# A change to a kernel

A Trainium2 kernel in raw Bass. Each change is traced through the code before it is run; then its result is given, and at the end why.

## The inputs

From the reference program:

~~~python
kernel_name = 'mk_adaln_d2_jaxref_r8_cc6af1'
~~~

The reference program's inputs, by name, type and shape:

~~~text
L0_attn_x: float32 [16, 256, 128]
L0_attn_Wq: float32 [128, 128]
L0_attn_Wk: float32 [128, 64]
L0_attn_Wv: float32 [128, 64]
L0_attn_Wo: float32 [128, 128]
L0_attn_head_scales: float32 [8]
L0_attn_head_dirs: float32 [8, 3]
L0_ffn_ln1_w: float32 [128]
L0_ffn_ln2_w: float32 [128]
L0_ffn_Wq: float32 [128, 128]
L0_ffn_Wk: float32 [128, 32]
L0_ffn_Wv: float32 [128, 32]
L0_ffn_Wo: float32 [128, 128]
L0_ffn_Wr: float32 [128, 8]
L0_ffn_Wg: float32 [8, 128, 256]
L0_ffn_Wu: float32 [8, 128, 256]
L0_ffn_Wd: float32 [8, 256, 128]
L0_c: float32 [16, 128]
L0_wmod: float32 [128, 768]
L1_attn_Wq: float32 [128, 128]
L1_attn_Wk: float32 [128, 128]
L1_attn_Wv: float32 [128, 128]
L1_attn_Wo: float32 [128, 128]
L1_ffn_Wr: float32 [128, 8]
L1_ffn_W1: float32 [8, 128, 512]
L1_ffn_W2: float32 [8, 512, 128]
L1_c: float32 [16, 128]
L1_wmod: float32 [128, 768]
~~~

## The kernel

This version passes the check below. Parts that the changes do not touch are left out, as marked.

~~~python
from contextlib import ExitStack
import numpy as np
import concourse.bass as bass
from concourse import mybir
ALU = mybir.AluOpType
ACT = mybir.ActivationFunctionType
F32 = mybir.dt.float32
F32R = mybir.dt.float32r
BF16 = mybir.dt.bfloat16
I32 = mybir.dt.int32
AX_X = mybir.AxisListType.X
P = 128
D = 128
S = 256
NB = 16
# ... lines 16 to 21 stand in the diff
E0, F0 = 8, 256
E1, F1 = 8, 512
CAP = TOKENS // E1
RING = 4
class Attn:
    def __init__(self, index, layer, mod, heads, kv, causal, window, scale):
        self.index = index
        self.layer = layer
        self.mod = mod
        self.parts = (1, 3, 4)[index]
        self.gates = ((0,), (2,), (0, 3))[index]
        self.heads = heads
        self.hd = D // heads
        self.kv = kv
        self.causal = causal
        self.window = window
# ... lines 38 to 42 left out
        self.pairs = heads // 2
        self.first = NB * index
    def q_cols(self):
        return 384 if self.causal else 512
# ... lines 47 to 51 left out
GROUPS = 4
HEADS_BEFORE = [0, NB * 8, NB * 24]
# ... lines 54 to 63 left out
def square_constants():
    a = np.arange(P)
    row, col = a[:, None], a[None, :]
    causal = np.where(col > row, MASKED, 0.0)
    window = np.where((col < 4) | (col >= row + 1), 0.0, MASKED)
    return np.stack([np.eye(P), causal, window, causal.T, window.T, row < col, np.ones((P, P))], 1).astype(np.float32)
def select_constants():
    out = np.zeros((P, 3, 4, GROUPS, P), np.float32)
    for c in CFGS:
        for g in range(GROUPS):
            for j in range(c.per_group):
                head = g * c.per_group + j
                kv = head // (c.heads // c.kv)
                for d in range(c.hd):
                    for slot, (qp, kp) in enumerate(((0, 0), (0, 1), (1, 0))):
# ... lines 79 to 82 left out
def max_place_constant():
    out = np.zeros((P, 2, GROUPS, P), np.float32)
    for c in CFGS[0:2]:
        for h in range(c.heads):
# ... lines 87 to 105 left out
def adaln_two_layers(nc, a, out):
    with ExitStack() as ctx:
        def sb(name, shape, dt=F32):
            return ctx.enter_context(nc.sbuf_tensor(name, shape, dt))
        def psum(name, shape, dt=F32):
            return ctx.enter_context(nc.psum_tensor(name, shape, dt))
        def sem(name):
            return ctx.enter_context(nc.semaphore(name))
        ps_max = psum("ps_max", [P, 2, 512])
# ... lines 115 to 118 left out
        work = (ps_work[:], ps_four[:, 3, :])
        x_all = sb("x_all", [P, NB * BLK, D])
        res_all = sb("res_all", [P, NB * BLK, D])
        res_words = res_all[:].rearrange("p a d -> p (a d)")
        squares = res_words[:, 0:7 * P].rearrange("p (n m) -> p n m", n=7)
# ... lines 124 to 130 stand in the diff
        max_place = sb("max_place", [P, 2, GROUPS, P], F32R)
        strips = sb("strips", [P, 2, 1 + 4 * 17])
        mod_t = sb("mod_t", [P, 2, 2, NB])
        expert_c = sb("expert_c", [P, 6, 8])
        half_neg = sb("half_neg", [P, 2])
        eps = sb("eps", [P, 2])
        one = sb("one", [P, 1])
# ... lines 138 to 157 left out
        mod = sb("mod", [P, RING, 4, D])
# ... lines 159 to 171 left out
        rope_a, rope_b = rope_ab[:, 0], rope_ab[:, 1]
        split = sb("split", [P, 2, 2, S], F32R)
        q_st = sb("q_st", [P, RING, GROUPS, S], F32R)
        k_st = sb("k_st", [P, RING, GROUPS, S], F32R)
# ... lines 176 to 182 stand in the diff
        o_strips = attn_f32[:, 2]
        recip = sb("recip", [P, 2, BLK * 16])
        o_both = sb("o_both", [P, 2, 2, S])
        o_tok = o_both[:, 0].rearrange("p a (k d) -> p a k d", d=D)
# ... lines 187 to 200 left out
        rt = mod[:].rearrange("p r a d -> p (r a d)").rearrange("p (n k e) -> p n k e", n=8, e=8)
# ... lines 202 to 231 left out
        pro_dve = sem("pro_dve")
# ... lines 233 to 262 left out
        k_mm = sem("k_mm")
        k_rope = sem("k_rope")
        k_sum = sem("k_sum")
        k_lo = sem("k_lo")
        v_mm = sem("v_mm")
# ... lines 268 to 276 stand in the diff
        exp_mm = sem("exp_mm")
        exp_done = sem("exp_done")
        values_mm = sem("values_mm")
        strips_out = sem("strips_out")
        combined = sem("combined")
# ... lines 282 to 332 left out
        X = a["L0_attn_x"].rearrange("b (k p) d -> p (b k) d", p=P)
        OUT = out.rearrange("b (k p) d -> p (b k) d", p=P)
        place_stage = res_words[:, 11 * P:11 * P + 2 * GROUPS * P]
        first_loads = [
            (ident, a["squares"][:, 0, :]), (c_rows[:, 0, :], a["L0_c"]), (c_rows[:, 1, :], a["L1_c"]),
# ... lines 338 to 342 left out
            (rope[:], a["rope"]), (strips[:], a["strips"]), (squares, a["squares"]),
# ... lines 344 to 356 left out
        ]
        def n_of(c, b):
            return b + c.first
        PREP = ["stat", "mod", "xhat", "sq", "hn", "ht", "q", "k", "qd", "v", "sel0", "sel1", "sel2", "sel3"]
        POST = ["combine", "ot", "y"]
# ... lines 362 to 368 stand in the diff
        def prep_names(c):
            return [n for n in PREP if n in order(c)]
        def post_names(c):
            return [n for n in order(c) if n in POST + ROUTE]
        NO_PE = ["stat", "xhat", "sq", "hn", "rstat", "rmul"]
# ... lines 374 to 377 left out
        def slots(c, with_post, with_prep, with_next):
            names = order(c)
            early = 3 * c.heads // 4
            table = [([], [], []) for _ in range(c.heads)]
            if with_next:
                for h in range(c.heads):
# ... lines 384 to 389 stand in the diff
        def opening(c):
            names = prep_names(c)
            return [(name, range(j * c.heads // len(names), (j + 1) * c.heads // len(names)))
                    for j, name in enumerate(names)]
        def walk(c, b, r, post, prep, maxima, names):
# ... lines 395 to 401 left out
        def at_least(eng, semaphore, value):
            if not isinstance(value, int) or value > 0:
                eng.wait_ge(semaphore, value)
        def n_of(c, b):
            return b + c.first
        def pairs_until(c, b):
            if isinstance(b, int) and b < 0:
# ... lines 409 to 419 left out
        def heads_until(c, b):
            if isinstance(b, int) and b < 0:
                return HEADS_BEFORE[c.index]
            return (b + 1) * c.heads + HEADS_BEFORE[c.index]
# ... lines 424 to 426 left out
        def flags(b):
            if not isinstance(b, int):
# ... lines 429 to 465 left out
        def pool_moe(pool):
            def chunk(t, s):
                pool.wait_ge(moe_gated, t + 1)
                xs = x_all[:, bass.ds(t * 4, 4), :]
                nc.gpsimd.tensor_tensor(xs, xs, moe_y[:, s], ALU.add).then_inc(moe_done, 1)
# ... lines 471 to 521 left out
        def dve_prologue(dve):
            nc.vector.memset(dir_rows[:], 0.0).then_inc(pro_dve, 1)
            dve.wait_ge(loads, 16 * len(first_loads))
            dve.wait_ge(pro_dve, 1)
            nc.vector.tensor_tensor(dir_rows[:, 0, :].rearrange("p (h e) -> p h e", e=16)[:, :, 0:3],
                                    ident[0:8, 0:8].unsqueeze(2).to_broadcast([8, 8, 3]),
                                    dirs[:, 0:3].unsqueeze(1).to_broadcast([8, 8, 3]), ALU.mult).then_inc(pro_dve, 1)
            dve.wait_ge(pro_dve, 2)
            nc.vector.tensor_scalar(dir_rows[:, 1, :], dir_rows[:, 0, :], dirs[:, 3:4], None,
                                    ALU.mult).then_inc(pro_dve, 1)
            dve.wait_ge(pro_act, 1)
            e = rt[:, 0, 0:2 * NB // 8, :].rearrange("p a b -> p (a b)")
            nc.vector.tensor_scalar(e, e, 1.0, None, ALU.add).then_inc(pro_dve, 1)
            dve.wait_ge(pro_dve, 4)
            nc.vector.reciprocal(e, e).then_inc(pro_dve, 1)
            dve.wait_ge(pro_dve, 5)
            nc.vector.tensor_tensor(silu_c[:].rearrange("p l b -> p (l b)"), ps_work[:, 0:2 * NB], e,
                                    ALU.mult).then_inc(pro_dve, 1)
            dve.wait_ge(pro_dve, 6)
            dve.wait_ge(pro_pe, 2)
            nc.vector.scalar_tensor_tensor(dir_mix[:], ident, 0.25, ps_work[:, P:2 * P], ALU.mult,
                                           ALU.add).then_inc(pro_dve, 1)
            dve.wait_ge(pro_pe, 3)
            both = ps_work[:, 0:4 * NB].rearrange("p (l k b) -> p l k b", l=2, k=2)
# ... lines 546 to 551 stand in the diff
            def link(ins):
                chain[0] += 1
                ins.then_inc(rt_chain, 1)
                dve.wait_ge(rt_chain, chain[0])
            shape = [P, NB * BLK, 8]
# ... lines 557 to 559 left out
            def first_of(prob, best, hot):
                link(nc.vector.tensor_reduce(best, prob, AX_X, ALU.max))
                link(nc.vector.tensor_tensor(rt[:, 3], prob, wide(best), ALU.is_equal))
                link(nc.vector.tensor_tensor(rt[:, 3], rt[:, 3], index_down, ALU.mult))
                link(nc.vector.tensor_reduce(rt1[:, 5, :], rt[:, 3], AX_X, ALU.max))
                link(nc.vector.tensor_tensor(hot, rt[:, 3], wide(rt1[:, 5, :]), ALU.is_equal))
            dve.wait_ge(rt_logit, (layer + 1) * NB)
            link(nc.vector.tensor_reduce(rt1[:, 0, :], logits[:], AX_X, ALU.max))
            nc.vector.tensor_tensor(rt[:, 0], logits[:], wide(rt1[:, 0, :]), ALU.subtract).then_inc(rt_diff, 1)
            dve.wait_ge(rt_exp, layer + 1)
            link(nc.vector.tensor_reduce(rt1[:, 1, :], rt[:, 1], AX_X, ALU.add))
# ... lines 571 to 573 left out
            if layer == 0:
                link(nc.vector.scalar_tensor_tensor(rt[:, 4], rt[:, 2], -2.0, rt[:, 1], ALU.mult, ALU.add))
                first_of(rt[:, 4], rt1[:, 4, :], rt[:, 5])
                link(nc.vector.tensor_tensor(rt[:, 2], rt[:, 2], rt[:, 5], ALU.add))
                link(nc.vector.tensor_tensor(rt[:, 2], rt[:, 2], rt[:, 1], ALU.mult))
                link(nc.vector.tensor_reduce(rt1[:, 6, :], rt[:, 2], AX_X, ALU.add))
# ... lines 580 to 585 left out
            earlier = ps_max[:, 0, 0:n * 8].rearrange("p (k e) -> p k e", e=8)
            counts = ps_max[:, 1, 0:n * 8].rearrange("p (k e) -> p k e", e=8)
            link(nc.vector.tensor_copy(rt[:, 3], counts))
            src, dst = 3, 4
            shift = 1
            while shift < n:
                link(nc.vector.tensor_copy(rt[:, dst, 0:shift], rt[:, src, 0:shift]))
                link(nc.vector.tensor_tensor(rt[:, dst, shift:], rt[:, src, shift:], rt[:, src, 0:n - shift], ALU.add))
                src, dst = dst, src
                shift *= 2
            link(nc.vector.tensor_tensor(rt[:, src], rt[:, src], counts, ALU.subtract))
            link(nc.vector.tensor_tensor(rt[:, src], rt[:, src], earlier, ALU.add))
            link(nc.vector.tensor_tensor(rt[:, src], rt[:, src], rt[:, 2], ALU.mult))
            link(nc.vector.tensor_reduce(rt1[:, 6, :], rt[:, src], AX_X, ALU.add))
            link(nc.vector.tensor_tensor(rt[:, 5], rt[:, 2], expert_c[:, 1:2, :].to_broadcast(shape), ALU.mult))
            link(nc.vector.tensor_reduce(rt1[:, 7, :], rt[:, 5], AX_X, ALU.add))
            token = expert_c[:, 2:6, :].rearrange("p a b -> p (a b)")
            link(nc.vector.tensor_scalar(rt1[:, 8, :], rt1[:, 6, :], float(CAP), None, ALU.is_lt))
            link(nc.vector.tensor_tensor(rt1[:, 7, :], rt1[:, 7, :], rt1[:, 6, :], ALU.add))
            link(nc.vector.tensor_tensor(rt1[:, 9, :], rt1[:, 7, :], token, ALU.subtract))
            link(nc.vector.tensor_tensor(rt1[:, 9, :], rt1[:, 9, :], rt1[:, 8, :], ALU.mult))
            link(nc.vector.tensor_tensor(slot_put[:], rt1[:, 9, :], token, ALU.add))
            link(nc.vector.tensor_tensor(slot_get[:], rt1[:, 7, :], rt1[:, 8, :], ALU.mult))
            nc.vector.tensor_tensor(rt1[:, 3, :], rt1[:, 3, :], rt1[:, 8, :], ALU.mult).then_inc(routed, 1)
        def dve_moe(dve):
            dve_route(dve, 0)
            def chunk(t, s):
                last = t * 2 * E0
                def unit(u):
                    n = t * 2 * E0 + u
                    dve.wait_ge(tanh_done, n + 1)
                    nc.vector.scalar_tensor_tensor(gated[:, u % 2, :], tanh_g[:, u % 2, :], 1.0,
                                                   ps_four[:, 2 * (u % 2), :], ALU.add, ALU.mult).then_inc(gated_done, 1)
# ... lines 619 to 622 left out
                def accumulate(e):
# ... lines 624 to 629 left out
                    for k in range(4):
                        y = ps_max[:, e % 2, k * D:(k + 1) * D]
                        if e == 0:
                            ins = nc.vector.tensor_scalar(acc[:, k, :], y, weight_t[:, k, e:e + 1], None, ALU.mult)
                        else:
                            ins = nc.vector.scalar_tensor_tensor(acc[:, k, :], y, weight_t[:, k, e:e + 1],
                                                                 acc[:, k, :], ALU.mult, ALU.add)
                    ins.then_inc(acc_done, 1)
# ... lines 638 to 647 left out
                nc.vector.tensor_tensor(moe_y[:, s], acc[:], res_all[:, bass.ds(t * 4, 4), :], ALU.add
# ... lines 649 to 653 left out
                for k in range(2):
                    ins = nc.vector.tensor_tensor(moe_y[:, s, 2 * k:2 * k + 2, :], moe_y[:, s, 2 * k:2 * k + 2, :],
                                                  gates_all[:, bass.ds(t * 2 + k, 1), :].to_broadcast([P, BLK, D]),
                                                  ALU.mult)
                ins.then_inc(moe_gated, 1)
# ... lines 659 to 663 left out
        def dve_route1(dve):
            dve_route(dve, 1)
            def expert(e, s):
                dve.wait_ge(ffn_mm, e + 1)
                if not isinstance(e, int) or e >= 2:
                    dve.wait_ge(ffn_store[s], 8 * (e - s))
                nc.vector.tensor_copy(y_rows[:, s].rearrange("p k d -> p (k d)"), ps_max[:, s, :]).then_inc(ffn_out, 1)
# ... lines 671 to 676 left out
            for b in range(NB):
# ... lines 678 to 684 left out
                nc.vector.tensor_tensor(xs, xs, y_all[:, b * BLK:(b + 1) * BLK, :], ALU.add).then_inc(final_done, 1)
        def pe_prologue(pe):
# ... lines 687 to 691 left out
            pe.wait_ge(pro_dve, 6)
            nc.tensor.matmul(ps_work[:, P:2 * P], dir_rows[:, 0, :], dir_rows[:, 1, :], start=True, stop=True
                             ).then_inc(pro_pe, 1)
            pe.wait_ge(pro_dve, 7)
            for layer in range(2):
                for k in range(2):
                    last = nc.tensor.matmul(ps_work[:, (2 * layer + k) * NB:(2 * layer + k + 1) * NB],
# ... lines 699 to 705 stand in the diff
            def chunk(t):
                x_t = ht_all[:, bass.ds(t * 512, 512)]
                def up(u):
                    n = t * 2 * E0 + u
                    e, f = u // 2, u % 2
                    at_least(pe, act_done, n - 1)
                    for i, w in enumerate((wg, wu)):
# ... lines 713 to 715 left out
                def down(u):
# ... lines 717 to 721 left out
                    for k in range(4):
                        last = nc.tensor.matmul(ps_max[:, e % 2, k * D:(k + 1) * D], act_t[:, f, k * P:(k + 1) * P],
                                                wd[:, e, f, :], start=(f == 0 and k == 0), stop=(f == 1),
                                                skip_group_check=True)
# ... lines 726 to 734 left out
        def pe_route1(pe):
            pe.wait_ge(rt_onehot, 1)
            pe.wait_ge(max_done, HEADS_BEFORE[2] + NB * CFGS[2].heads)
            hot = one_hot[:].rearrange("p k e -> p (k e)")
            n = NB * BLK * 8
            nc.tensor.matmul(ps_max[:, 0, 0:n], upper_ones[:, 0, :], hot, start=True, stop=True)
            nc.tensor.matmul(ps_max[:, 1, 0:n], upper_ones[:, 1, :], hot, start=True, stop=True).then_inc(rt_rank_mm, 1)
            def expert(e, s):
# ... lines 743 to 754 left out
                for k in range(4):
                    for f in range(F1 // P):
                        last = nc.tensor.matmul(ps_max[:, s, k * D:(k + 1) * D], hid_t[:, s, f, k * P:(k + 1) * P],
# ... lines 758 to 766 left out
        def _(sp):
# ... lines 768 to 770 left out
            for dst, src in first_loads[0:5]:
                sp.dma_start(dst, src).then_inc(loads, 16)
            sp.dma_start(x_all[:, 0:k, :], X[:, 0:k, :]).then_inc(x_first, 16)
            for dst, src in first_loads[5:]:
                sp.dma_start(dst, src).then_inc(loads, 16)
# ... lines 776 to 778 left out
            for dst, src in late_loads:
                sp.dma_start(dst, src).then_inc(loads_late, 16)
# ... lines 781 to 791 left out
        def _(pool):
            def ones_column(c):
                if c.index > 0:
                    pool.wait_ge(values_mm, HEADS_BEFORE[c.index])
                v = v_all[:, 0:RING * BLK * c.kv * (c.hd + 1)].rearrange("p (n e) -> p n e", e=c.hd + 1)
                nc.gpsimd.memset(v[:, :, c.hd:c.hd + 1], 1.0).then_inc(ones_ready, 1)
            nc.gpsimd.memset(zeros, 0.0).then_inc(zeros_ready, 1)
            nc.gpsimd.memset(half_neg[:], -0.5)
            nc.gpsimd.memset(eps[:], LN_EPS)
            nc.gpsimd.memset(one[:], 1.0)
            ones_column(CFGS[0])
# ... lines 803 to 809 stand in the diff
                    src = w[:, 0, :].rearrange("p (h e) -> p h e", e=c.hd)
                    dst = w[:, 1, :].rearrange("p (h e) -> p h e", e=c.hd)
                    if c.layer == 0:
                        nc.gpsimd.tensor_copy(dst[:, :, 0:half], src[:, :, half:])
                        last = nc.gpsimd.tensor_copy(dst[:, :, half:], src[:, :, 0:half])
                    else:
                        nc.gpsimd.tensor_copy(dst[:, :, 0:half], src[:, :, 1::2])
                        last = nc.gpsimd.tensor_copy(dst[:, :, half:], src[:, :, 0::2])
# ... lines 818 to 820 left out
            def prep(c, b, r, name):
                n, r2 = n_of(c, b), r % 2
                if name == "stat":
                    pool.wait_ge(mv_done, n + 1)
                    nc.gpsimd.tensor_tensor(var_eps[:, r2, :], mean_var[:, r2, :, 1], eps[:], ALU.add
# ... lines 826 to 829 left out
                if name == "mod" and c.index > 0:
                    pool.wait_ge(mod_out, n + 1)
                    scale = mod[:, r, c.index, :]
                    nc.gpsimd.tensor_tensor(scale, scale, one[:].to_broadcast([P, D]), ALU.add).then_inc(mod_scale, 1)
                if c.index == 1:
                    if name == "xhat":
                        pool.wait_ge(h_mul, n - NB + 1)
                        nc.gpsimd.tensor_tensor(h_tok[:, r], h_tok[:, r],
                                                mod[:, r, 0:1, :].to_broadcast([P, BLK, D]), ALU.add
                                                ).then_inc(h_done, 1)
                    if name == "sq":
                        pool.wait_ge(ssq_done, n - NB + 1)
                        nc.gpsimd.tensor_tensor(ssq_eps[:, r2, :], ssq[:, r2, :], eps[:], ALU.add
# ... lines 843 to 846 left out
                if name in ("q", "k"):
# ... lines 848 to 853 left out
                    if c.index > 0 or i == 1:
                        nc.gpsimd.tensor_tensor(split[0:m, i, 0, :], rope_a[0:m, i, :], rope_b[0:m, i, :], ALU.add)
                        nc.gpsimd.tensor_tensor(rope_a[0:m, i, :], rope_a[0:m, i, :], rope_b[0:m, i, :],
                                                ALU.add).then_inc(sum_done, 1)
# ... lines 858 to 860 left out
                    else:
                        nc.gpsimd.tensor_tensor(rope_a[0:m, i, :], rope_a[0:m, i, :], rope_b[0:m, i, :],
                                                ALU.add).then_inc(sum_done, 1)
            def post(c, b, r, name):
                if name == "y" and c.index != 1:
                    pool.wait_ge(y_out, n_of(c, b) + 1)
                    xs = x_all[:, bass.ds(b * BLK, BLK), :]
                    nc.gpsimd.tensor_tensor(xs, xs, y_tok[:, r % 2], ALU.add).then_inc(x_done, 1)
                if name == "rstat":
                    m, r2 = routed_before(c, b), r % 2
                    if c.index == 1:
                        pool.wait_ge(rt_ssq, b + 1)
                        nc.gpsimd.tensor_tensor(var_eps_rt[:, r2, :], ssq_rt[:, r2, :], eps[:], ALU.add
                                                ).then_inc(rt_var, 1)
                    else:
                        pool.wait_ge(rt_mv, b + 1)
                        nc.gpsimd.tensor_tensor(var_eps_rt[:, r2, :], mean_var_rt[:, r2, :, 1], var_eps_rt[:, r2, :],
                                                ALU.add).then_inc(rt_var, 1)
# ... lines 879 to 881 left out
                if name == "rmul" and c.index == 2:
                    pool.wait_ge(rt_mul, routed_before(c, b) + 1)
                    nc.gpsimd.tensor_tensor(hn_rt[:, r % 2], hn_rt[:, r % 2],
                                            mod[:, r, 1:2, :].to_broadcast([P, BLK, D]), ALU.add).then_inc(rt_h, 1)
            def maxima(c, b, r, name):
                pass
            def start(c):
# ... lines 889 to 893 left out
                if c.index == 0:
                    pool.wait_ge(loads_late, 16 * len(late_loads))
                    nc.gpsimd.tensor_copy(upper_ones[:], squares[:, 5:7, :]).then_inc(ones_ready, 1)
# ... lines 897 to 910 left out
        def _(act):
            act_prologue(act)
            def load_select(c):
                at_least(act, sel_mm, 4 * c.first)
                act.wait_ge(sel_load, 16 * (c.index + 1))
                nc.scalar.copy(select[:].rearrange("p b g m -> p (b g m)"), stage).then_inc(select_ready, 1)
            def prep(c, b, r, name):
                n, r2 = n_of(c, b), r % 2
                if name == "mod":
# ... lines 920 to 923 left out
                    nc.scalar.copy(mod[:, r, 0:c.parts, :].rearrange("p a d -> p (a d)"),
                                   work[bank_of(c, name)][:, 0:c.parts * D]).then_inc(mod_out, 1)
                if name == "sq":
# ... lines 927 to 932 left out
                if name == "ht":
# ... lines 934 to 950 left out
                if name[:3] == "sel":
# ... lines 952 to 956 left out
                    src = work[bank_of(c, name)].rearrange("p (g s) -> p g s", g=2)
                    if j < 2:
                        nc.scalar.copy(dst, src).then_inc(sel_out, 1)
# ... lines 960 to 962 left out
            def post(c, b, r, name):
# ... lines 964 to 976 left out
                if name == "rht":
                    act.wait_ge(rt_ht_mm, m + 1)
                    src = work[bank_of(c, name)][:, 0:S]
# ... lines 980 to 983 left out
                    else:
                        nc.scalar.copy(ht_rt[:, r2, :], src).then_inc(rt_ht_out, 1)
# ... lines 986 to 991 left out
            def maxima(c, b, r, name):
# ... lines 993 to 997 left out
                nc.scalar.copy(max_t[0:c.heads, r2, :], work[bank_of(c, name)][0:c.heads, 0:S]).then_inc(mt_hi, 1)
# ... lines 999 to 1008 left out
            def pair_out(c, b, p):
                base = 32 * (p % 4)
                act.wait_ge(values_mm, HEADS_BEFORE[c.index] + b * c.heads + 2 * p + 2)
# ... lines 1012 to 1015 left out
            def segment(c, b, r):
                w = c.q_cols()
                for h, (_, before, behind) in enumerate(slots(c, *flags(b))):
                    walk(c, b, r, post, prep, maxima, before)
                    hn = HEADS_BEFORE[c.index] + b * c.heads + h
                    act.wait_ge(exp_mm, hn + 1)
# ... lines 1022 to 1039 left out
        def _(dve):
            dve_prologue(dve)
            def prep(c, b, r, name):
                n, r2 = n_of(c, b), r % 2
                if name == "stat":
                    if c.index == 0:
                        if isinstance(b, int) and b < 2:
# ... lines 1047 to 1063 left out
                if name == "mod":
                    dve.wait_ge(mod_out, n + 1)
                    for g, part in enumerate(c.gates):
                        gate = mod[:, r, part, :]
# ... lines 1068 to 1071 left out
                    for g, part in enumerate(c.gates):
# ... lines 1073 to 1076 left out
                    if c.index > 0 and isinstance(b, int) and b == 0:
                        dve.wait_ge(select_ready, c.index + 1)
                    for g, part in enumerate(c.gates):
                        dst = block_of(gates_all, b) if part >= 2 else mod[:, r, part, :]
                        last = nc.vector.tensor_tensor(dst, gate_tmp[:, g, 0, :], gate_tmp[:, g, 1, :], ALU.mult)
                    last.then_inc(gate_done, 1)
                if name == "xhat":
# ... lines 1084 to 1089 left out
                    if c.index == 1:
                        dve.wait_ge(xhat_done, n + 1)
                        dve.wait_ge(mod_scale, n - NB + 1)
                        nc.vector.tensor_tensor(h_tok[:, r], h_tok[:, r],
                                                mod[:, r, 1:2, :].to_broadcast([P, BLK, D]), ALU.mult
                                                ).then_inc(h_mul, 1)
                if name == "hn":
# ... lines 1097 to 1116 left out
            def post(c, b, r, name):
                n, r2 = n_of(c, b), r % 2
                if name == "combine":
                    dve.wait_ge(combined, n + 1)
                    at_least(dve, ot_mm, n)
                    rows = BLK * c.heads
                    po = work[bank_of(c, name)][:, 0:rows * (c.hd + 1)].rearrange("p (h e) -> p h e", e=c.hd + 1)
                    nc.vector.reciprocal(recip[:, r2, 0:rows], po[:, :, c.hd]).then_inc(recip_done, 1)
                    dve.wait_ge(recip_done, n + 1)
                    nc.vector.tensor_tensor(o_tok[:, r2].rearrange("p k (h e) -> p (k h) e", e=c.hd),
                                            po[:, :, 0:c.hd],
                                            recip[:, r2, 0:rows].unsqueeze(2).to_broadcast([P, rows, c.hd]),
                                            ALU.mult).then_inc(o_done, 1)
                if name == "y":
                    dve.wait_ge(y_mm, n + 1)
                    y = work[bank_of(c, name)][:, 0:S].rearrange("p (k d) -> p k d", k=BLK)
                    if c.index != 1:
                        if isinstance(b, int):
                            at_least(dve, x_done, NB * (c.index == 2) + b)
                        nc.vector.tensor_tensor(y_tok[:, r2], y, mod[:, r, 0:1, :].to_broadcast([P, BLK, D]),
                                                ALU.mult).then_inc(y_out, 1)
                    else:
                        nc.vector.tensor_tensor(y_tok[:, r2], y, h_tok[:, r], ALU.add).then_inc(y_out, 1)
# ... lines 1140 to 1155 left out
                if name == "rmul":
# ... lines 1157 to 1162 left out
                    else:
# ... lines 1164 to 1168 left out
                        dve.wait_ge(rt_xhat, b + 1)
                        dve.wait_ge(mod_scale, NB + b + 1)
                        nc.vector.tensor_tensor(hn_rt[:, r2], hn_rt[:, r2], mod[:, r, 2:3, :].to_broadcast([P, BLK, D]),
                                                ALU.mult).then_inc(rt_mul, 1)
# ... lines 1173 to 1188 stand in the diff
                    dve.wait_ge(mt_hi, n + 1)
                    nc.vector.tensor_tensor(max_t[32:32 + c.heads, r2, :], work[bank_of(c, name)][0:c.heads, 0:S],
                                            max_t[0:c.heads, r2, :].bitcast(F32), ALU.subtract).then_inc(mt_out, 1)
                else:
                    j = int(name[5])
                    dve.wait_ge(place_mm, 2 * n + j + 1)
                    half = q_st[:, r, 2 * j:2 * j + 2, :]
# ... lines 1196 to 1201 stand in the diff
                    prep(c, 1, 1, name)
                    for h in heads:
                        head_max(c, 0, 0, h)
                for name in MAXIMA:
                    maxima(c, 0, 0, name)
            def segment(c, b, r):
                for h, (max_heads, before, behind) in enumerate(slots(c, *flags(b))):
# ... lines 1209 to 1221 left out
        def _(pe):
            pe_prologue(pe)
            def prep(c, b, r, name, free):
                n, r2 = n_of(c, b), r % 2
                m = c.kv * c.hd
                bank = work[bank_of(c, name)]
                at_least(pe, *free)
                if name == "mod":
                    pe.wait_ge(c_bcast_done, n + 1)
                    nc.tensor.matmul(bank[:, 0:c.parts * D], c_bcast[:, r2, :],
                                     wmod[:, c.layer, c.mod:c.mod + c.parts * D],
                                     start=True, stop=True).then_inc(mod_mm, 1)
                if name == "ht":
                    if c.index == 1:
                        pe.wait_ge(hn_done, n - NB + 1)
                        src = hn_tok[:, r2]
                    else:
                        pe.wait_ge(xhat_done, n + 1)
                        src = h_tok[:, r]
                    for k in range(BLK):
                        last = nc.tensor.transpose(bank[:, k * P:(k + 1) * P], src[:, k, :], ident)
                    last.then_inc(ht_mm, 1)
                if name == "q":
                    pe.wait_ge(ht_out, n + 1)
                    for i in range(2):
                        last = nc.tensor.matmul(bank[:, i * S:(i + 1) * S], wq[:, c.index, i, :], h_t[:, r2, :],
                                                start=True, stop=True)
                    last.then_inc(q_mm, 1)
                if name == "k":
                    for i in range(2):
                        last = nc.tensor.matmul(bank[0:m, i * S:(i + 1) * S], wk[c.index][:, i, :],
                                                h_t[:, r2, :], start=True, stop=True)
                    last.then_inc(k_mm, 1)
                if name == "qd":
                    pe.wait_ge(q_sum, n + 1)
                    nc.tensor.matmul(bank[:, 0:S], dir_mix[:], rope_a[:, 0, :], start=True, stop=True
                                     ).then_inc(qd_mm, 1)
                if name == "v":
                    for k in range(BLK):
                        last = nc.tensor.matmul(bank[:, k * P:k * P + m], h_t[:, r2, k * P:(k + 1) * P],
                                                wv[c.index], start=True, stop=True)
                    last.then_inc(v_mm, 1)
                if name[:3] == "sel":
                    j = int(name[3])
                    i, rows = j // 2, (P, m)[j // 2]
                    if j % 2 == 0:
                        pe.wait_ge((q_lo, k_lo)[i], n + 1)
                    for g in range(2):
                        for part in range(2):
                            last = nc.tensor.matmul(bank[:, g * S:(g + 1) * S],
                                                    select[0:rows, 2 * i + part, 2 * (j % 2) + g, :],
                                                    split[0:rows, i, part, :], start=(part == 0), stop=(part == 1))
                    last.then_inc(sel_mm, 1)
            def post(c, b, r, name, free):
                n, r2 = n_of(c, b), r % 2
                bank = work[bank_of(c, name)]
                pe.wait_ge(*free)
                if name == "combine":
                    pe.wait_ge(strips_out, pairs_until(c, b))
                    w = 4 * (c.hd + 1)
                    columns = bank[:, 0:BLK * c.heads * (c.hd + 1)].rearrange(
                        "p (k g j i e) -> p k g i j e", k=BLK, g=c.pairs // 4, i=2, e=c.hd + 1)
                    for k in range(BLK):
                        for g in range(c.pairs // 4):
                            for i in range(2):
                                at = i * S + k * P
                                last = nc.tensor.matmul(columns[:, k, g, i], o_strips[:, g, at:at + P],
                                                        strips[:, c.kind, 1:1 + w], start=True, stop=True)
                    last.then_inc(combined, 1)
                if name == "ot":
                    pe.wait_ge(o_done, n + 1)
                    for k in range(BLK):
                        last = nc.tensor.transpose(bank[:, k * P:(k + 1) * P], o_tok[:, r2, k, :], ident)
                    last.then_inc(ot_mm, 1)
                if name == "y":
                    pe.wait_ge(ot_out, n + 1)
                    for k in range(BLK):
                        last = nc.tensor.matmul(bank[:, k * P:(k + 1) * P], o_t[:, r2, k * P:(k + 1) * P],
                                                wo[:, c.index, :], start=True, stop=True)
                    last.then_inc(y_mm, 1)
                if name == "rht":
# ... lines 1303 to 1306 left out
                    for k in range(BLK):
                        last = nc.tensor.transpose(bank[:, k * P:(k + 1) * P], hn_rt[:, r2, k, :], ident)
                    last.then_inc(rt_ht_mm, 1)
                if name == "rlog":
                    pe.wait_ge(rt_ht_out, routed_before(c, b) + 1)
                    for k in range(BLK):
                        last = nc.tensor.matmul(bank[:, k * 8:(k + 1) * 8], ht_rt[:, r2, k * P:(k + 1) * P],
                                                wr[:, c.layer, :], start=True, stop=True)
                    last.then_inc(rt_logit_mm, 1)
            def max_scores(c, b, r, h):
                n = n_of(c, b)
                hn = HEADS_BEFORE[c.index] + b * c.heads + h
                g, base = h // c.per_group, (h % c.per_group) * c.strip
                rows = slice(base, base + c.krows)
                if h == 0:
                    pe.wait_ge(sel_out, 4 * n + 4)
# ... lines 1323 to 1339 stand in the diff
                                                k_st[rows, r, g, :], start=True, stop=True)
                    last.then_inc(max_mm, 1)
            def exp_scores(c, b, r, h):
                n = n_of(c, b)
                hn = HEADS_BEFORE[c.index] + b * c.heads + h
                g, base = h // c.per_group, (h % c.per_group) * c.strip
                rows = slice(base, base + c.krows + 2)
                if h == 0:
                    pe.wait_ge(place_done, 2 * n + 2)
                if h >= 3:
                    pe.wait_ge(exp_done, hn - 2)
                elif isinstance(b, int) and b == 0:
                    at_least(pe, exp_done, HEADS_BEFORE[c.index])
                else:
                    at_least(pe, exp_done, hn + 1 - (h + c.heads - max(k for k in range(c.heads) if k % 3 == h)))
                bank = ps_exp[:, h % 3, :]
# ... lines 1356 to 1367 stand in the diff
                last = nc.tensor.matmul(bank[:, S:S + w], k_st[rows, r, g, P:S], q_st[rows, r, g, second],
                                        start=False, stop=True, skip_group_check=True)
                last.then_inc(exp_mm, 1)
            def values(c, b, r, h):
                hn = HEADS_BEFORE[c.index] + b * c.heads + h
                pe.wait_ge(exp_done, hn + 1)
# ... lines 1374 to 1377 left out
                kv = h // (c.heads // c.kv)
                for kb in range(BLK):
                    first = P if c.causal and kb == 1 else 0
                    last = nc.tensor.matmul(ps_out[0:c.hd + 1, (h % 2) * S + first:(h % 2 + 1) * S],
                                            v_tok[c.index][:, r, kb, kv, :],
                                            probs[:, h % 4, kb * S:kb * S + S - first],
                                            start=(kb == 0), stop=(kb == 1), skip_group_check=True)
                last.then_inc(values_mm, 1)
            def maxima(c, b, r, name, free):
                n, r2 = n_of(c, b), r % 2
# ... lines 1388 to 1397 stand in the diff
                    last.then_inc(mt_mm, 1)
                else:
                    j = int(name[5])
                    pe.wait_ge(mt_out, n + 1)
                    for g in range(2):
                        last = nc.tensor.matmul(bank[:, g * S:(g + 1) * S], max_place[:, c.kind, 2 * j + g, :],
                                                max_t[:, r2, :], start=True, stop=True)
                    last.then_inc(place_mm, 1)
            readers = {"mod": (mod_out, 1, 1), "ht": (ht_out, 1, 1), "q": (q_rope, 1, 1), "k": (k_rope, 1, 1),
                       "v": (v_out, 1, 1), "combine": (o_done, 1, 1), "ot": (ot_out, 1, 1), "y": (y_out, 1, 1),
                       "rows": (mt_out, 1, 1), "place0": (place_done, 2, 1), "place1": (place_done, 2, 2)}
# ... lines 1409 to 1427 left out
            def start(c):
                if c.index == 2:
                    free = {0: (rt_logit, NB), 1: (act_done, TOKENS // 512 * 2 * E0)}
                else:
                    free = {0: (y_out, c.first), 1: (o_done, c.first)}
# ... lines 1433 to 1440 left out
                for name, heads in opening(c):
                    prep_step(c, 1, 1, name)
                    for h in heads:
# ... lines 1444 to 1446 left out
            def segment(c, b, r):
# ... lines 1448 to 1450 left out
                for h, (max_heads, before, behind) in enumerate(slots(c, *flags(b))):
# ... lines 1452 to 1457 left out
                    elif flags(b)[0]:
                        values(c, b - 1, (r - 1) % RING, c.heads - 2 + h)
                    walk(c, b, r, *steps, behind)
            def finish(c):
                for h in (c.heads - 2, c.heads - 1):
# ... lines 1463 to 1472 left out
_SHAPES = {"squares": square_constants, "rope": rope_tables, "experts": expert_constants,
# ... lines 1474 to 1494 left out
~~~

## The check

Each version is built for the chip and then run in the instruction-level simulator with its race detector on. The run must end, and the outputs must be finite and agree with the reference within bounds. A version can fail by a data race, a semaphore race, a deadlock, NaN or inf, wrong values, a read of memory that it has not written, or a refusal by the build. The simulator fills memory that was never written with NaN and refuses most reads of bytes that still belong to an earlier tile.

## Change 1, to the kernel above

~~~diff
--- before.py
+++ after.py
@@ -16,6 +16,7 @@
 BLK = S // P
 TOKENS = NB * S
 LN_EPS = 1e-5
+LEAST = -3e38
 MASKED = -1e30
 CLIP = 100.0
 RSQRT_D = float(D) ** -0.5
@@ -124,7 +125,7 @@
         ident_sb = sb("ident", [P, P])
         ident = ident_sb[:]
         ident_bf = sb("ident_bf", [P, P], BF16)
-        masks = sb("masks", [P, 4, P], BF16)
+        masks = sb("masks", [P, 2, P], BF16)
         upper_ones = sb("upper_ones", [P, 2, P], BF16)
         rope = sb("rope", [P, 4, S])
         select = sb("select", [P, 4, GROUPS, P], F32R)
@@ -176,7 +177,9 @@
         v_all = sb("v_all", [P, RING * BLK * 16 * 9])
         v_tok = [v_all[:, 0:RING * BLK * c.kv * (c.hd + 1)].rearrange(
             "p (r k h e) -> p r k h e", r=RING, k=BLK, h=c.kv) for c in CFGS]
-        row_max = sb("row_max", [P, 2, 3, 16])
+        row_max = sb("row_max", [P, 2, BLK, 16])
+        wait_cell = sb("wait_cell", [P, 2])
+        q_masks = sb("q_masks", [P, 3, P])
         max_t = sb("max_t", [P, 2, S], F32R)
         attn_f32 = sb("attn_f32", [P, 4, 2, 512])
         probs = attn_f32[:, 0:2].rearrange("p a b c -> p (a b) c")
@@ -268,9 +271,9 @@
         v_out = sem("v_out")
         sel_mm = sem("sel_mm")
         sel_out = sem("sel_out")
+        window_open = sem("window_open")
         max_mm = sem("max_mm")
         max_done = sem("max_done")
-        max_all = sem("max_all")
         mt_mm = sem("mt_mm")
         mt_hi = sem("mt_hi")
         mt_out = sem("mt_out")
@@ -362,7 +365,7 @@
         MAXIMA = ["rows", "place0", "place1"]
         ROUTE = ["rstat", "rmul", "rht", "rlog"]
         def order(c):
-            return (["stat", "mod", "combine", "xhat", "ot"] + (["sq", "y", "hn", "ht"] if c.index == 1 else ["ht", "y"])
+            return (["stat", "combine", "mod", "xhat", "ot"] + (["sq", "y", "hn", "ht"] if c.index == 1 else ["ht", "y"])
                     + (["q", "k", "qd", "v", "sel0", "sel1", "sel2", "rows", "sel3"] if c.index == 0 else
                        ["q", "k", "rstat", "v", "sel0", "rmul", "sel1", "sel2", "rht", "sel3", "rows", "rlog"])
                     + ["place0", "place1"])
@@ -384,6 +387,8 @@
                     table[h * early // c.heads][0].append(h)
             for j, name in enumerate(names):
                 at = 2 + j * (2 * c.heads - 2) // len(names)
+                if name == "combine":
+                    at = max(at, 3)
                 if (name in POST + ROUTE and with_post) or (name in PREP and with_prep) or (name in MAXIMA and with_next):
                     table[at // 2][1 + at % 2].append(name)
             return table
@@ -546,6 +551,10 @@
             nc.vector.tensor_copy(mod_t[:, :, 0, :], both[:, :, 0, :])
             nc.vector.tensor_scalar(mod_t[:, :, 1, :], both[:, :, 1, :], 1.0, None, ALU.add).then_inc(pro_dve, 1)
             nc.vector.memset(o_strips, 0.0)
+            nc.vector.tensor_copy(q_masks[:, 0, :], squares[:, 1, :])
+            nc.vector.tensor_copy(q_masks[:, 1, :], squares[:, 2, :])
+            nc.vector.tensor_copy(q_masks[:, 2, :], squares[:, 1, :]).then_inc(pro_dve, 1)
+            dve.wait_ge(pro_dve, 9)
             nc.vector.tensor_copy(max_place[:].rearrange("p k g m -> p (k g m)"), place_stage).then_inc(pro_dve, 1)
         chain = [0]
         def dve_route(dve, layer):
@@ -699,7 +708,7 @@
                                             wmod[:, layer, k * D:(k + 1) * D], silu_c[:, layer, :],
                                             start=True, stop=True)
             last.then_inc(pro_pe, 1)
-            pe.wait_ge(pro_dve, 9)
+            pe.wait_ge(pro_dve, 10)
             pe.wait_ge(ones_ready, 2)
         def pe_moe(pe):
             pe.wait_ge(rt_logit, NB)
@@ -803,7 +812,7 @@
             nc.gpsimd.memset(max_t[:].bitcast(F32), 0.0).then_inc(ones_ready, 1)
             pool.wait_ge(loads, 16 * len(first_loads))
             nc.gpsimd.tensor_copy(ident_bf[:], squares[:, 0, :])
-            nc.gpsimd.tensor_copy(masks[:], squares[:, 1:5, :])
+            nc.gpsimd.tensor_copy(masks[:], squares[:, 3:5, :])
             def rotate(c):
                 for w in (wq[:, c.index], wk[c.index]):
                     half = c.hd // 2
@@ -1173,16 +1182,23 @@
             def head_max(c, b, r, h):
                 n, r2 = n_of(c, b), r % 2
                 hn = HEADS_BEFORE[c.index] + b * c.heads + h
-                parts = 3 if c.causal else 2
                 dve.wait_ge(max_mm, hn + 1)
+                if c.causal:
+                    nc.vector.tensor_copy(wait_cell[:, 0:1], one[:])
                 if h == 0:
                     at_least(dve, mt_mm, n - 1)
-                src = ps_max[:, h % 2, 0:c.q_cols()].rearrange("p (k s) -> p k s", k=parts)
-                nc.vector.tensor_reduce(row_max[:, r2, 0:parts, h], src, AX_X, ALU.max).then_inc(max_done, 1)
-                if h == c.heads - 1 and c.causal:
-                    dve.wait_ge(max_done, hn + 1)
-                    nc.vector.tensor_tensor(row_max[:, r2, 1, 0:c.heads], row_max[:, r2, 1, 0:c.heads],
-                                            row_max[:, r2, 2, 0:c.heads], ALU.max).then_inc(max_all, 1)
+                    if c.causal and not isinstance(n, int):
+                        nc.vector.tensor_copy(wait_cell[:, 1:2], one[:])
+                if c.causal:
+                    for k, (first, last) in enumerate(((0, P), (P, 3 * P))):
+                        ins = nc.vector.tensor_tensor_reduce(
+                            ps_max[:, h % 2, first:last], ps_max[:, h % 2, first:last],
+                            q_masks[:].rearrange("p n m -> p (n m)")[:, first:last], 1.0, LEAST, ALU.add, ALU.max,
+                            row_max[:, r2, k, h:h + 1])
+                    ins.then_inc(max_done, 1)
+                else:
+                    src = ps_max[:, h % 2, 0:c.q_cols()].rearrange("p (k s) -> p k s", k=BLK)
+                    nc.vector.tensor_reduce(row_max[:, r2, :, h], src, AX_X, ALU.max).then_inc(max_done, 1)
             def maxima(c, b, r, name):
                 n, r2 = n_of(c, b), r % 2
                 if name == "rows":
@@ -1196,6 +1212,9 @@
                     nc.vector.tensor_tensor(half, half.bitcast(F32), work[bank_of(c, name)].rearrange("p (g s) -> p g s", g=2),
                                             ALU.add).then_inc(place_done, 1)
             def start(c):
+                if c.index == 1:
+                    nc.vector.memset(q_masks[:, 1, :], 0.0).then_inc(window_open, 1)
+                    dve.wait_ge(window_open, 1)
                 for name in prep_names(c):
                     prep(c, 0, 0, name)
                 for name, heads in opening(c):
@@ -1323,17 +1342,9 @@
                 at_least(pe, max_done, hn - 1)
                 bank = ps_max[:, h % 2, :]
                 if c.causal:
-                    nc.tensor.matmul(bank[:, 0:P], ident_bf[:], masks[:, 0, :], start=True, stop=False,
-                                     skip_group_check=True)
-                    nc.tensor.matmul(bank[:, 2 * P:3 * P], ident_bf[:], masks[:, 0, :], start=False, stop=False,
-                                     skip_group_check=True)
-                    if c.window:
-                        nc.tensor.matmul(bank[:, P:2 * P], ident_bf[:], masks[:, 1, :], start=False, stop=False,
-                                         skip_group_check=True)
-                    nc.tensor.matmul(bank[:, 0:P], q_st[rows, r, g, 0:P], k_st[rows, r, g, 0:P], start=False,
-                                     stop=True, skip_group_check=True)
-                    nc.tensor.matmul(bank[:, P:3 * P], q_st[rows, r, g, P:S], k_st[rows, r, g, :], start=False,
-                                     stop=True, skip_group_check=True).then_inc(max_mm, 1)
+                    nc.tensor.matmul(bank[:, 0:P], q_st[rows, r, g, 0:P], k_st[rows, r, g, 0:P], start=True, stop=True)
+                    nc.tensor.matmul(bank[:, P:3 * P], q_st[rows, r, g, P:S], k_st[rows, r, g, :], start=True,
+                                     stop=True).then_inc(max_mm, 1)
                 else:
                     for k in range(BLK):
                         last = nc.tensor.matmul(bank[:, k * S:(k + 1) * S], q_st[rows, r, g, k * P:(k + 1) * P],
@@ -1356,12 +1367,12 @@
                 second = slice(P, S) if c.causal else slice(0, S)
                 w = second.stop - second.start
                 if c.causal:
-                    nc.tensor.matmul(bank[:, 0:P], ident_bf[:], masks[:, 2, :], start=True, stop=False,
+                    nc.tensor.matmul(bank[:, 0:P], ident_bf[:], masks[:, 0, :], start=True, stop=False,
                                      skip_group_check=True)
-                    nc.tensor.matmul(bank[:, S:S + P], ident_bf[:], masks[:, 2, :], start=False, stop=False,
+                    nc.tensor.matmul(bank[:, S:S + P], ident_bf[:], masks[:, 0, :], start=False, stop=False,
                                      skip_group_check=True)
                     if c.window:
-                        nc.tensor.matmul(bank[:, P:S], ident_bf[:], masks[:, 3, :], start=False, stop=False,
+                        nc.tensor.matmul(bank[:, P:S], ident_bf[:], masks[:, 1, :], start=False, stop=False,
                                          skip_group_check=True)
                 nc.tensor.matmul(bank[:, 0:S], k_st[rows, r, g, 0:P], q_st[rows, r, g, :], start=not c.causal,
                                  stop=True, skip_group_check=True)
@@ -1388,10 +1399,7 @@
                 bank = work[bank_of(c, name)]
                 pe.wait_ge(*free)
                 if name == "rows":
-                    if c.causal:
-                        pe.wait_ge(max_all, n + 1)
-                    else:
-                        pe.wait_ge(max_done, HEADS_BEFORE[c.index] + (b + 1) * c.heads)
+                    pe.wait_ge(max_done, HEADS_BEFORE[c.index] + (b + 1) * c.heads)
                     for k in range(BLK):
                         last = nc.tensor.transpose(bank[0:c.heads, k * P:(k + 1) * P],
                                                    row_max[:, r2, k, 0:c.heads], ident)
~~~

### Trace

1. The diff, hunk by hunk.
 - `LEAST = -3e38` is added.
 - `masks` shrinks from 4 to 2 blocks of BF16.
 - `row_max` goes from `[P,2,3,16]` to `[P,2,BLK,16]`. `wait_cell [P,2]` and `q_masks [P,3,P]` are new, in F32.
 - Semaphore `max_all` goes and `window_open` comes.
 - `order` swaps "mod" and "combine". `slots` clamps combine to `at >= 3`.
 - The DVE prologue gets three copies into `q_masks`, one `pro_dve` increment and a wait for 9. The PE wait goes from 9 to 10.
 - Pool fills `masks` from `squares[:, 3:5]`.
 - `head_max` uses `tensor_tensor_reduce` over `ps_max`. DVE `start(1)` zeroes `q_masks[:, 1]`.
 - `max_scores` loses its mask matmuls. `exp_scores` renumbers its masks. "rows" waits on `max_done` only.

2. `pro_dve` count. The memset gives 1, the first product 2, `dir_rows[:,1]` 3, the add 4, the reciprocal 5, silu 6, `dir_mix` 7 and `mod_t` 8. The old `max_place` gave 9. Now the last `q_masks` copy gives 9 and `max_place` gives 10. `dve.wait_ge(pro_dve, 9)` is met by the line above it, and PE's `wait_ge(pro_dve, 10)` still covers `max_place`. PE's waits for 6 and 7 lie before the insertion. This closes.

3. Are the `q_masks` bytes written before use? The source `squares` is among the first loads, and the DVE prologue waits for `16 * len(first_loads)`. The three copies fill columns 0:128 (causal), 128:256 (window) and 256:384 (causal). Only the third increments, but the Trainium skill gives VectorE a strict FIFO queue, and the wait for 9 stands after all three. The DRAIN warning about same-engine reads is met by that wait.

4. Do the masks sit on the right columns? The old code put causal on bank 0:P, causal on 2P:3P and window on P:2P if `c.window`. The new operands are `q_masks` flat 0:128 for k=0 and 128:384 for k=1, added to the same bank columns. That matches for a windowed configuration. For a causal configuration without a window the middle block must be zero, and `start(1)` does `memset(q_masks[:, 1, :], 0.0)`. This is right if configuration 0 has the window and configuration 1 does not. The CFGS lines are left out, so no fault can be shown here.

5. Is that memset ordered? Every earlier reader of block 1 is a DVE `head_max` of configuration 0. After its last head, DVE's maxima wait for `place_mm`. PE issues that after "rows", which waited for all `max_done`, so the readers are complete. `window_open` reaches 1 and is waited for before any `head_max` of configuration 1. It is incremented once, outside the block loop.

6. Operands of `tensor_tensor_reduce`. in0 is PSUM fp32, in1 is SBUF fp32, out is the same PSUM range, and the accumulator output is `row_max[:, r2, k, h:h+1]` in SBUF. The skill allows one PSUM tensor input, and a 4-byte write to PSUM is legal. Output and input coincide exactly, and a PSUM operand rules out the 2-port mode, so the split-half hazard does not arise. Scale 1.0, seed -3e38, add then max: each row has an unmasked diagonal element, so the result is the true masked maximum. -3e38 is finite in fp32.

7. Bank ownership over heads. At h=0 PE writes bank 0 and at h=1 bank 1. At h=2 PE waits for `max_done >= hn-1`, which is head 0's increment. That increment sits on the second DVE instruction, behind the k=0 one in FIFO order. The in-place PSUM write of head 0 is therefore finished before PE returns to bank 0. For a middle head, h=5, the wait is for head 3's increment on bank 1. DVE and PE are always on different banks.

8. `start=True` twice in one bank: does the second clear harm the first? The first matmul writes 0:P and is a complete single-matmul group. Clearing bits leaves data, and nothing accumulates there later. All 384 columns are written before DVE reads them. DVE's write changes no bits, and the next user of this bank in the attention code starts with `start=True`. Later users, `pe_route1` and `down`, also clear first.

9. `row_max` reuse. At h=0 DVE waits for `mt_mm >= n-1`, so the transposes of block n-2, which used the same r2, are done. This wait precedes both reductions. "rows" for n waits for `max_done` = before + (b+1)*heads. For configuration 0, block 0, that is 8, the last head's increment. Both k rows are final by then, so the merge and its semaphore can go together. Is a waiter on `max_all` left? The printed one is replaced. The transpose reads k in 0..1, which matches the shape.

10. `wait_cell` copies. The source `one` is written by Pool before Pool's `ones_ready` increments. PE waits for `ones_ready` 2 before any score, and DVE's `wait_ge(max_mm, hn+1)` stands before the copy, so the read is ordered. The destination is never read. Successive writes come from one in-order engine.

11. `masks` indices. Pool copies squares 3 and 4, causal.T and window.T, into 0 and 1. `exp_scores` now uses 0 and 1. These agree.

12. The order swap. Configuration 0 has 18 names and 8 heads. Combine has j=1, so at = 2 + 14//18 = 2, clamped to 3: behind h=1. Mod has j=2, so at = 2 + 28//18 = 3: the same list, after combine. Configuration 1 has 23 names and 16 heads: combine gets 2 + 30//23 = 3, mod gets 4. PE issues `values(c.heads - 2 + h)` at h=1 just before walking behind, so the last pair's values are queued before combine waits for `strips_out`. Without the clamp that would be a cycle.

13. Can mod behind combine form a cycle through ACT? In configuration 0 ACT's mod copy now also falls behind h=1 and waits for PE's mod matmul, which follows combine, which needs `strips_out` from the last `pair_out`. This closes only if ACT runs that `pair_out` before its behind walk. ACT's segment body after `exp_mm` is left out, so this stays an open risk. DVE takes combine, then mod, the same order as PE.

14. Work banks. `bank_of` is left out. If it alternates over PE steps, the swap exchanges the banks of combine and mod only, and y, ot and ht keep theirs. `start` waits for `o_done` at `c.first` for bank 1. That increment follows the last combine, which is behind all earlier bank 1 work, so it stays sufficient. Bank 0 is closed by `y_out`. The steady-state bookkeeping is in lines left out; `readers` is keyed by name and holds both.

15. Space. `q_masks` adds 1536 bytes and `wait_cell` 8; `masks` returns 512 and `row_max` 128. Growth is about 0.9 KiB per partition, and the total cannot be formed.

16. Weighing. No printed line shows a fault. The riskiest new access is the in-place PSUM write by DVE in `head_max`, closed by `at_least(pe, max_done, hn - 1)` with the increment on the second reduction. What remains is the unseen place of ACT's last `pair_out`, where a deadlock would be the likeliest failure. The forecast is that the version passes.

Verdict before the run: it passes the check (chance of passing: 75 in 100).

### Result

The version failed with a data race.

~~~text
RaceCondition: Single-core race (core 0)
WRITE(wait_cell) without proper synchronization with prior op WRITE(wait_cell) which is DVE instruction #40, but this WRITE is only synchronized with DVE instructions through #38.
Prior Instruction I-4504 : DVE TensorCopy wait:S[max_mm]>=1 out=[dt.float32@wait_cell_set:[[2, 128], [1, 1]]] in=[dt.float32@one_set:[[1, 128], [1, 1]]] 
Current Instruction I-4511 : DVE TensorCopy wait:S[max_mm]>=2 out=[dt.float32@wait_cell_set:[[2, 128], [1, 1]]] in=[dt.float32@one_set:[[1, 128], [1, 1]]] 
~~~

## Trying a fix

The message names two writes of the same wait_cell column: I-4504, DVE instruction #40, which waited for max_mm >= 1 (head 0), and I-4511, which waited for max_mm >= 2 (head 1). The latter is synchronized with DVE only through #38. Both are `nc.vector.tensor_copy(wait_cell[:, 0:1], one[:])`, added by the change. PE's first two heads wait for no `max_done`, so `max_mm` 2 proves nothing about head 0's copy; step 10 relied on queue order, which proves no completion. `wait_cell[:, 1:2]` is likewise rewritten per block: `mt_mm >= n - 1` reaches back only to block n-2. A repair must order each copy behind the preceding head. `max_done >= hn` before the copies does so for both columns, and keeps the copies before the reductions.

~~~diff
--- before.py
+++ after.py
@@ -1183,4 +1183,6 @@
                 n, r2 = n_of(c, b), r % 2
                 hn = HEADS_BEFORE[c.index] + b * c.heads + h
+                if c.causal:
+                    at_least(dve, max_done, hn)
                 dve.wait_ge(max_mm, hn + 1)
                 if c.causal:
~~~

The last reduction of head hn-1 increments `max_done` and stands behind that head's copies in DVE's in-order stream, so count hn covers both columns. Head 0 needs no wait, and configuration 1 starts at 128, which configuration 0 has supplied. DVE waits only for its own earlier work, so no cycle is added. The main risk is a fault hidden so far: the unseen order of ACT's last `pair_out` around combine and mod. Chance of passing: 80 in 100.

The patched version passed the check.

The run confirms that `at_least(dve, max_done, hn)` cures the race and meets no deadlock or space refusal (the patched version was not run on a chip). "likewise" is wrong for column 1: a block's first `max_mm` already implies the preceding block's head 0. "must order each copy behind the preceding head" is too strong: columns chosen by `h % 2`, with the per-block copy moved to a third column, would use the existing two-head order (this was not run).

## Why change 1 failed

The deciding rule comes from the message: two DVE writes to the same bytes need a semaphore path or an explicit drain between them, and queue order does not count. Before the change `head_max` wrote no scratch cell: each head wrote its own `row_max` column, and `mt_mm` covered reuse two blocks later. Only the checker objects here: every copy writes 1.0 from `one`, and nothing printed reads `wait_cell`.

The trace in hindsight. Step 10 went wrong. It wrote "The destination is never read. Successive writes come from one in-order engine", and so closed a write-after-write on issue order. Step 3 had just leaned on an explicit wait because of the DRAIN warning about same-engine reads, so the same question was due here.

Step 7 already held the needed arithmetic: PE waits for `hn-1`, so reuse is protected at a distance of two heads. `ps_max[:, h % 2, ...]` fits that distance; `wait_cell[:, 0:1]` has distance one. Trying heads 0 and 1 would have shown it. Step 16's "No printed line shows a fault" is false for the same reason: the `wait_cell[:, 0:1]` copy was printed.

Step 13 left a possible deadlock open. The patched version keeps the changed order and the clamp and ran to its end, so the simulator met no such cycle.

To carry over. When an added Vector instruction writes bytes that an earlier one wrote, compare the distance at which the bytes are reused with the distance the existing semaphores prove complete. An output nobody reads still needs that path, or an explicit drain, under this checker.
